# A change to a kernel

A Trainium2 kernel in raw Bass. Each change is traced through the code before it is run; then its result is given, and at the end why.

## The inputs

From the reference program:

~~~python
kernel_name = 'mk_lm_tower_d1_tok_ids768_r4_87e100'
~~~

The reference program's inputs, by name, type and shape:

~~~text
x: int32 [8, 1024]
mask_BS_i2_0: int32 [8, 1024]
L0_tok_token_table: float32 [8000, 192]
L0_tok_segm_table: float32 [3, 192]
L0_attn_qkv_weight: float32 [576, 192]
L0_attn_proj_weight: float32 [192, 192]
L0_ffn_w1: float32 [768, 192]
L0_ffn_b1: float32 [768]
L0_ffn_alpha_w1: float32 [768]
L0_ffn_alpha_a1: float32 [192]
L0_ffn_w2: float32 [192, 768]
L0_ffn_b2: float32 [192]
L0_ffn_alpha_w2: float32 [192]
L0_ffn_alpha_a2: float32 [768]
~~~

## The kernel

This version passes the check below. Parts that the changes do not touch are left out, as marked.

~~~python
from contextlib import ExitStack
import concourse.bass as bass
from concourse import mybir
F32 = mybir.dt.float32
F16 = mybir.dt.float16
BF16 = mybir.dt.bfloat16
I32 = mybir.dt.int32
ALU = mybir.AluOpType
ACT = mybir.ActivationFunctionType
X = mybir.AxisListType.X
P = 128
B, SEQ = 8, 1024
C = 192
H, D = 12, 16
HID = 768
TB = SEQ // P
TH = TB // 2
NQ = TH * P
HALVES = 2 * B
KC = C // 2
HB = HID // P
WB = 3 * C // KC
GH = 4
HG = H // GH
VE = D + 1
VW = H * VE + 2 * D - VE
GROUPS = 2 * H
UNITS = HG * TB
EPS = 1e-5
QN, QP = -8.0, 7.0
GELU_CLIP = 10.0
ROUND = 1.5 * 2.0 ** 23
MAGIC = float(0x5F3759DF)
QK_SCALE = 64.0
# ... lines 35 to 56 stand in the diff
; D2
# ... lines 58 to 90 stand in the diff
    with ctx:
        def sb(name, shape, dt=F32):
            return ctx.enter_context(nc.sbuf_tensor(name, shape, dt))
        def sem(name):
            return ctx.enter_context(nc.semaphore(name))
        h_all = sb("h_all", [P, B * TB * C])
        probs = sb("probs", [P, 2, GH, NQ])
        qT = sb("qT", [P, 2, H // 2, SEQ], F16)
        kA = sb("kA", [P, 2, H // 2, SEQ], F16)
        kB = sb("kB", [P, 2, H // 2, SEQ], F16)
        v_sb = sb("v_sb", [P, 2, TB, VW])
        o_nat = sb("o_nat", [P, TH, C])
        hT = sb("hT", [KC, TH, 2, P])
# ... lines 104 to 106 left out
        hq = sb("hq", [P, HB, NQ], BF16)
        sq = sb("sq", [P, 2, 2 * C])
        hn, oT = o_nat, hT
        qk = [o_nat[:, 2 * t:2 * t + 2].rearrange("p t c -> p (t c)") for t in range(2)]
# ... lines 111 to 115 left out
        xqT = stack_f[0:KC, 0:2 * NQ].bitcast(BF16).rearrange("p (k n) -> p k n", k=2)
# ... lines 117 to 126 left out
        wmean = sb("wmean", [KC, 2, GROUPS])
        wpT = sb("wpT", [KC, 2, C])
        w1T = sb("w1T", [KC, 2, HID], BF16)
        w2T = sb("w2T", [P, HB, C], BF16)
        a1, ia1, a2, ia2 = (sb(n, [P, 1]) for n in ("a1", "ia1", "a2", "ia2"))
        bound, qlo, qhi = (sb(n, [P, 1]) for n in ("bound", "qlo", "qhi"))
        aw1_sb, iaw1, s1_sb, b1_sb = (sb(n, [P, HB]) for n in ("aw1_sb", "iaw1", "s1_sb", "b1_sb"))
        aw2c, iaw2 = sb("aw2c", [KC, 2]), sb("iaw2", [KC, 2])
        s2_row, b2_row = sb("s2_row", [P, C]), sb("b2_row", [P, C])
        ident = sb("ident", [P, P])
        ident_h = sb("ident_h", [P, P], F16)
        ident_b = sb("ident_b", [P, P], BF16)
        idx_in = sb("idx_in", [P, 2, B, TB], I32)
# ... lines 140 to 163 stand in the diff
            sem(n) for n in ("scores_mm", "exp_done", "heads_mm", "heads_out"))
        squared, summed = sem("squared"), sem("summed")
        out_ready, stored = sem("out_ready"), sem("stored")
        job_mm = {k: sem(f"{k}_mm") for k in PER_HALF}
        job_out = {k: sem(f"{k}_out") for k in PER_HALF}
        def nth(half, t, per):
            return half * per + (t + 1)
        def out_count(job, half):
            kind, t = job
            return (half * PER_HALF[kind] + (t + 1)) * EVACS.get(kind, 1)
        def h_tile(half, t):
            return h_all[:, bass.ds(half * (TH * C) + t * C, C)]
        def bank(job):
            return ps_j[:, bank_of(job), :]
        def bank16(job, dt):
# ... lines 179 to 186 stand in the diff
                    one(2 + k, turn * 4 + (2 + k), turn * 2 + (1 + k // 2))
            for s in range(HALVES - 2, HALVES + 2):
                one(s, s, s // 2)
        block = ctx.enter_context(nc.Block())
        @block.sync
        def _(sp):
            sp.dma_start(idx_in[:, 0], x_tok.rearrange("b (p j) -> p b j", j=TB)).then_inc(idx_loaded, 16)
            sp.dma_start(idx_in[:, 1], x_seg.rearrange("b (p j) -> p b j", j=TB)).then_inc(idx_loaded, 16)
            pos_v = pos.rearrange("(p j) c -> p (j c)", j=TB)
            def load_pos(b):
                sp.dma_start(h_all[:, b * TB * C:(b + 1) * TB * C], pos_v).then_inc(pos_loaded, 16)
                sp.wait_ge(pos_loaded, 16 * (b + 1))
# ... lines 199 to 206 stand in the diff
                if not job_runs("Y", s0):
                    return
                y = job_half("Y", s)
                sp.wait_ge(out_ready, nth(y, 0, 1))
                sp.dma_start(out_rows[:, bass.ds(b - 1, 1), s0 % 2 * TH * C:(s0 % 2 + 1) * TH * C],
# ... lines 212 to 214 left out
            sp.wait_ge(stored, 16 * HALVES)
        @block.gpsimd
        def _(pool):
            def gather(table, which, half, done):
                for j in range(TH):
                    t = half * TH + j
                    nc.gpsimd.indirect_dma_start(
                        out=h_all[:, t * C:(t + 1) * C], out_offset=None, in_=table,
                        in_offset=bass.IndirectOffsetOnAxis(ap=idx[:, which, t:t + 1], axis=0),
                        compute_op=ALU.add).then_inc(done, 16)
            for m in (ident, ident_h, ident_b):
                nc.gpsimd.memset(m[:], 0.0).then_inc(pool_step, 1)
            for n, m in enumerate((ident, ident_h, ident_b)):
# ... lines 228 to 258 stand in the diff
                    pool.wait_ge(job_out["B"], nth(half, t, TH))
                    if job_half("B", s0) or t >= 2:
                        pool.wait_ge(summed, half * TH + (t - 1))
                    nc.gpsimd.tensor_tensor(sq[:, t % 2], qk[t], qk[t], ALU.mult).then_inc(squared, 1)
            def add_result(s0, s):
# ... lines 264 to 266 left out
                pool.wait_ge(job_out["Y"], nth(y, TH - 1, TH))
                nc.gpsimd.tensor_tensor(y_sb, y_sb, b2_row[:].unsqueeze(1).broadcast_to([P, TH, C]),
                                        ALU.add).then_inc(pool_step, 1)
                pool.wait_ge(pool_step, y + 4)
                hv = h_all[:, bass.ds(y * (TH * C), TH * C)]
                nc.gpsimd.tensor_tensor(hv, hv, gelu_f[:, TH * C:2 * TH * C],
                                        ALU.add).then_inc(out_ready, 1)
# ... lines 274 to 278 left out
        def _(act):
            act.dma_start(aa1_in, aa1.unsqueeze(0).broadcast_to([P, C])).then_inc(aw_loaded, 16)
            act.dma_start(aa2_in, aa2.unsqueeze(0).broadcast_to([P, HID])).then_inc(aw_loaded, 16)
            act.dma_start(aw1_sb[:], aw1.rearrange("(p j) -> p j", j=HB)).then_inc(aw_loaded, 16)
            act.dma_start(b1_sb[:], b1.rearrange("(p j) -> p j", j=HB)).then_inc(aw_loaded, 16)
            act.dma_start(aw2c[:], aw2.rearrange("(p r) -> p r", r=2)).then_inc(aw_loaded, 16)
# ... lines 285 to 303 stand in the diff
                if j == 0 and job_runs("Y", s0):
                    act.wait_ge(out_ready, nth(job_half("Y", s), 0, 1))
                nc.scalar.activation(gelu[:, j], bank(("X", j)), ACT.Gelu, bias=b1_sb[:, j:j + 1],
                                     scale=s1_sb[:, j:j + 1]).then_inc(job_out["X"], 1)
# ... lines 308 to 311 left out
            def one(s0, s, b):
                for u in range(UNITS):
                    work = UNIT_WORK[u]
                    if u == X_UNIT and job_runs("X", s0):
                        for j in range(HB):
                            gelu_out(s0, s, j)
                    for pair in range(2):
# ... lines 319 to 328 stand in the diff
            steps = {"done": 0, "turns": 0}
            def link(ins):
                steps["done"] += 1
                ins.then_inc(dve_step, 1)
                dve.wait_ge(dve_step, steps["turns"] + steps["done"])
            ts = nc.vector.tensor_scalar
            tt = nc.vector.tensor_tensor
# ... lines 336 to 345 left out
            def norm_stats(which, half):
                gate()
                for t in range(TH):
                    last = nc.vector.bn_stats(st[:, which, t], h_tile(half, t))
                link(last)
                gate()
                for t in range(TH):
                    last = nc.vector.bn_aggr(mv[:, which, t], st[:, which, t])
                link(last)
                link(ts(vn[:, which], mv[:, which, :, 1], EPS, None, ALU.add))
            def norm_roots(s0):
                lo = 0 if job_runs("P", s0) else 1
                hi = 2 if job_runs("H", s0) else 1
                if lo < hi:
                    rsqrt(rn[:, lo:hi], vn[:, lo:hi], wn[:, lo:hi])
            def first_norm(s0, s):
                half = job_half("N", s)
                for t in range(TH):
                    ts(hn[:, t], h_tile(half, t), mv[:, 0, t, 0:1], rn[:, 0, t:t + 1],
                       ALU.subtract, ALU.mult).then_inc(hn_ready, 1)
# ... lines 366 to 374 stand in the diff
                nc.vector.tensor_reduce(vq[:, t], sq[:, t % 2].rearrange("p (g d) -> p g d", d=D),
                                        X, ALU.add).then_inc(summed, 1)
            def qk_roots(s0, s):
                dve.wait_ge(summed, nth(job_half("B", s), TH - 1, TH))
                link(ts(vq[:], vq[:], 1.0 / (D * QK_SCALE ** 2), EPS / QK_SCALE ** 2, ALU.mult, ALU.add))
                rsqrt(rq[:], vq[:], wq_[:])
            def split_qk(s0, s, t):
                half, h0 = job_half("D", s), job_half("D", s0)
                g = lambda a: a.rearrange("p (g d) -> p g d", d=D)
                if TH * h0 + t:
                    dve.wait_ge(stack_ready, half * TH + t)
                link(tt(g(qkn), g(qk[t]), rq[:, t, 0:GROUPS].unsqueeze(2).broadcast_to([P, GROUPS, D]), ALU.mult))
                if t == 0 and job_runs("X", s0):
                    dve.wait_ge(job_mm["X"], nth(job_half("X", s), HB - 1, HB))
                if TH * h0 + t >= 2:
                    dve.wait_ge(job_mm["E"], half * TH + (t - 1))
                for n, (hi, lo) in enumerate((((0, 2, 1), (2, 4, 1)), ((0, 4, 2), (1, 4, 2)))):
                    src = qkn[:, n * C:(n + 1) * C].rearrange("p (h d) -> p h d", d=D)
                    src = src.unsqueeze(2).broadcast_to([P, H, 2, D])
                    part = stack[:, t % 2, n]
                    high = part[:, :, hi[0]:hi[1]:hi[2], :]
                    nc.vector.tensor_copy(high, src).then_inc(dve_step, 1)
                    steps["done"] += 1
                dve.wait_ge(dve_step, steps["turns"] + steps["done"])
                for n, (hi, lo) in enumerate((((0, 2, 1), (2, 4, 1)), ((0, 4, 2), (1, 4, 2)))):
                    src = qkn[:, n * C:(n + 1) * C].rearrange("p (h d) -> p h d", d=D)
                    src = src.unsqueeze(2).broadcast_to([P, H, 2, D])
                    part = stack[:, t % 2, n]
                    high = part[:, :, hi[0]:hi[1]:hi[2], :]
                    last = tt(part[:, :, lo[0]:lo[1]:lo[2], :], src, high, ALU.subtract)
                last.then_inc(stack_ready, 1)
# ... lines 406 to 408 left out
            def second_norm(s0, s):
                half = job_half("I", s)
                link(ts(ra2[:], rn[:, 1], ia1[:], None, ALU.mult))
                for t in range(TH):
                    last = ts(xf[:, t], h_tile(half, t), mv[:, 1, t, 0:1], ra2[:, t:t + 1],
                              ALU.subtract, ALU.mult)
                link(last)
                quantise(xq, xf, xf, QN, QP).then_inc(xq_ready, 1)
            def quantise_gelu(s0, s, t):
                dve.wait_ge(job_out["X"], nth(job_half("X", s), t, HB))
                link(ts(gelu[:, t], gelu[:, t], ia2[:], qlo[:], ALU.mult, ALU.max))
                link(ts(gelu[:, t], gelu[:, t], qhi[:], ROUND, ALU.min, ALU.add))
                ts(hq[:, t], gelu[:, t], ROUND, None, ALU.subtract).then_inc(hq_ready, 1)
            def job_result(s0, s, kind, t):
                if not job_runs(kind, s0):
                    return
# ... lines 425 to 445 stand in the diff
                    if h0 or t:
                        dve.wait_ge(job_out["F"], half * TH + t)
# ... lines 448 to 476 stand in the diff
                    link(ts(a[:], a[:], 1.0 / n, None, ALU.mult))
                    link(nc.vector.reciprocal(ia[:], a[:]))
                link(ts(bound[:], ia2[:], -GELU_CLIP, None, ALU.mult))
                link(stt(out=bound[:], in0=ia2[:], scalar=GELU_CLIP, in1=bound[:], op0=ALU.mult, op1=ALU.max))
                link(ts(qhi[:], bound[:], QP, None, ALU.min))
                link(ts(qlo[:], bound[:], -1.0, QN, ALU.mult, ALU.max))
                link(ts(s1_sb[:], aw1_sb[:], a1[:], None, ALU.mult))
# ... lines 484 to 495 stand in the diff
                last = nc.vector.tensor_copy(wT[:, :, 2 * C:3 * C],
                                             ps_j[0:KC, 2, 0:2 * C].rearrange("p (k c) -> p k c", k=2))
                link(last)
                nc.vector.tensor_copy(wpT[:], ps_o[0:KC, 0:2 * C].rearrange("p (k c) -> p k c", k=2))
                for k in range(2):
# ... lines 501 to 550 stand in the diff
                steps["turns"] = turn * LINKS_PER_TURN
                for k in range(4):
                    one(2 + k, turn * 4 + (2 + k))
            assert steps["done"] - before == LINKS_PER_TURN, steps["done"] - before
            steps["turns"] = ((B - 2) // 2 - 1) * LINKS_PER_TURN
            for s in range(HALVES - 2, HALVES + 2):
                one(s, s)
        @block.tensor
        def _(pe):
# ... lines 560 to 566 stand in the diff
                        nc.tensor.transpose(ps_j[0:KC, k, r * KC:(r + 1) * KC], wq_nat[:, r, cols], ident[0:KC, 0:KC])
                    for r in range(2):
                        nc.tensor.transpose(ps_j[0:KC, 2, k * C + r * KC:k * C + (r + 1) * KC],
                                            wq_nat[:, 4 + r, cols], ident[0:KC, 0:KC])
                    for r in range(2):
# ... lines 572 to 595 stand in the diff
                    if j % 2 == 0 and (u or attends(s0 - 1)):
                        pe.wait_ge(exp_done, 2 * UNITS * s + (2 * u - 1 + j // 2))
                    head = GH * group + j
                    k = kA if head % 2 == 0 else kB
                    last = mm(ps_s[:, j], k[:, par, head // 2, m * P:(m + 1) * P],
                              qT[:, par, head // 2, nh * NQ:(nh + 1) * NQ], start=True, stop=True)
                    if j % 2:
                        last.then_inc(scores_mm, 1)
            def heads(s0, s, u):
                par = s0 // 2 % 2
                group, m = divmod(u, TB)
                if u == 0 and s0 % 2 == 0:
                    pe.wait_ge(job_out["C"], (s + 2) * TH)
# ... lines 609 to 611 left out
                for j in range(GH):
                    last = mm(ps_o[32 * j:32 * j + 2 * D, :], v_sb[:, par, m, (GH * group + j) * VE:(GH * group + j) * VE + 2 * D],
                              probs[:, u % 2, j], start=(m == 0), stop=(m == TB - 1))
                last.then_inc(heads_mm, 1)
            def job(s0, s, kind, t):
                if not job_runs(kind, s0):
                    return
                half, h0 = job_half(kind, s), job_half(kind, s0)
                prior = job_before((kind, t), s0)
                if prior:
                    (pk, pt), back = prior
                    pe.wait_ge(job_out[pk], out_count((pk, pt), job_half(pk, s - back)))
                ps = bank((kind, t))
                if kind == "A":
                    pe.wait_ge(hn_ready, nth(half, t, TH))
                    for k in range(2):
                        last = nc.tensor.transpose(ps[0:KC, k * P:(k + 1) * P], hn[:, t, k * KC:(k + 1) * KC], ident[:])
                if kind == "B":
                    pe.wait_ge(job_out["A"], nth(half, t, TH))
                if kind in "BC":
                    lo, hi = (0, 2 * C) if kind == "B" else (2 * C, 3 * C)
                    for k in range(2):
                        last = mm(ps[:, 0:hi - lo], hT[:, t, k], wT[:, k, lo:hi], start=(k == 0), stop=(k == 1))
                if kind in "DE":
                    pe.wait_ge(stack_ready, nth(half, t, TH))
                    for i in range(H // 2):
                        src = stack[:, t % 2, "DE".index(kind), 2 * i:2 * i + 2].rearrange("p h a d -> p (h a d)")
                        last = nc.tensor.transpose(bank16((kind, t), F16)[:, i * P:(i + 1) * P], src, ident_h[:])
                if kind == "F":
                    if t == 0:
                        pe.wait_ge(heads_out, nth(half, HG - 1, HG))
                    for g in range(HG):
                        last = nc.tensor.transpose(ps[:, g * P:(g + 1) * P], o_sb[:, g, t * P:(t + 1) * P], ident[:])
                if kind == "G":
                    pe.wait_ge(job_out["F"], nth(half, t, TH))
                    for k in range(2):
                        last = nc.tensor.transpose(ps[0:KC, k * P:(k + 1) * P], o_nat[:, t, k * KC:(k + 1) * KC], ident[:])
                if kind == "H":
                    pe.wait_ge(job_out["G"], nth(half, t, TH))
                    for k in range(2):
                        last = mm(ps[:, 0:C], oT[:, t, k], wpT[:, k], start=(k == 0), stop=(k == 1))
                if kind == "I":
                    if t == 0:
                        pe.wait_ge(xq_ready, nth(half, 0, 1))
                    for k in range(2):
                        last = nc.tensor.transpose(bank16((kind, t), BF16)[0:KC, k * P:(k + 1) * P],
                                                   xq[:, t, k * KC:(k + 1) * KC], ident_b[:])
                if kind == "X":
                    if t == 0:
# ... lines 661 to 666 stand in the diff
                    for j in range(HB):
                        last = mm(ps[:, 0:C], hq[:, j, t * P:(t + 1) * P], w2T[:, j], start=(j == 0), stop=(j == HB - 1))
                last.then_inc(job_mm[kind], 1)
            def one(s0, s, b):
                for u in range(UNITS):
# ... lines 672 to 678 left out
                        heads(s0, s, u - 1)
                    elif not u and attends(s0 - 1):
                        heads(s0 - 1, s - 1, UNITS - 1)
                    for kind, t in second:
# ... lines 683 to 688 stand in the diff
        'L0_attn_proj_weight', 'L0_ffn_w1', 'L0_ffn_b1', 'L0_ffn_alpha_w1', 'L0_ffn_alpha_a1',
        'L0_ffn_w2', 'L0_ffn_b2', 'L0_ffn_alpha_w2', 'L0_ffn_alpha_a2']
def positions():
    import numpy as np
    at = np.arange(SEQ, dtype=np.float32)[:, None]
# ... lines 694 to 711 left out
~~~

## The check

Each version is built for the chip and then run in the instruction-level simulator with its race detector on. The run must end, and the outputs must be finite and agree with the reference within bounds. A version can fail by a data race, a semaphore race, a deadlock, NaN or inf, wrong values, a read of memory that it has not written, or a refusal by the build. The simulator fills memory that was never written with NaN and refuses most reads of bytes that still belong to an earlier tile. The race detector takes semaphore waits and drains, with what follows from them, as order. Queue order serves between TensorE's matmuls and transposes, except in the row-tile case below; on another engine it does not order a compute instruction's write after an earlier compute instruction's read, whatever the distance. It also counts as data races, when nothing orders them, two engines on one PSUM bank and 32-partition quadrant, reads included; two matmuls from different row tiles of one tiling mode into one bank and quadrant; and two Pool instructions in which different Q7 cores both read or both write the same 16 partitions, the cores being counted from each operand's start partition. A wait on an engine's compute instruction covers its earlier compute instructions. Most reads of SBUF or PSUM bytes last written under another tensor's name are refused, padding included.

## Change 1, to the kernel above

~~~diff
--- before.py
+++ after.py
@@ -35,22 +35,22 @@
 SCORE_SCALE = D ** -0.5 / QK_SCALE ** 2
 PLAN = """
 Y0 ; Y1
-Y2 ; Y3
+Y2 ; Y3 w0
 F0 ; F1
 F2 ; F3 G0
 G1 P0 ; G2
 G3 H0 ; H1
 H2 ; H3 l0
-;
-; R0 m0 N0
+W0 W1 W2 ;
+W3 W4 W5 ; R0 m0 N0
 ;
 ;
 ; I0 I1
 I2 I3 A0 ; A1 A2
-X0 X1 B0 ; A3 B1 X2 X3 r0 B2 X4 X5 r1 B3 C0 C1 C2 r2 r3 S0 n0
+A3 X0 X1 B0 ; B1 X2 X3 r0 B2 X4 X5 r1 B3 C0 C1 C2 r2 r3 S0 n0
 ;
-C3 n1 x0 ;
-; x1
+C3 ;
+; n1 x0 x1
 ; D0
 E0 n2 ; D1
 x2 E1 n3 ;
@@ -58,33 +58,45 @@
 E2 x3 ; D3
 E3 x4 x5 ;
 """
-JOB_KINDS = "ABCDEFGHIXY"
+JOB_KINDS = "ABCDEFGHIWXY"
 UNIT_WORK = [[[(w[0], int(w[1])) for w in half.split()] for half in line.split(";")]
              for line in PLAN.strip().split("\n")]
 UNIT_WORK += [[[], []]] * (UNITS - len(UNIT_WORK))
-WORK = [w for unit in UNIT_WORK for part in unit for w in part]
-JOBS = [w for w in WORK if w[0] in JOB_KINDS]
+JOBS = [w for unit in UNIT_WORK for part in unit for w in part if w[0] in JOB_KINDS]
 X_UNIT = next(u for u, unit in enumerate(UNIT_WORK) if ("X", 0) in unit[0])
+FIRST_PLAN = """
+P0 R0 N0 A0 A1 A2 A3 P0' R0' B0 B1 r0 B2 r1 B3 r2 C0 C1 r3 S0 n0 C2 C3
+D0 n1 E0 N0' D1 E1 n2 A0' D2 E2 n3 A1' A2' A3' D3 E3
+B0' r0' B1' r1' B2' r2' B3' r3' C0' C1' S0' n0' C2' D0' E0' n1' C3' D1' E1' n2' D2' E2' n3' D3' E3'
+"""
+FIRST_WORK = [(w[0], int(w[1]), -1 if w[2:] else -2) for w in FIRST_PLAN.split()]
 BANKS = 3
-ACT_SQUARES = (-2, -1, 0)
 IN_TURN = [w for w in JOBS if w[0] not in "XB"]
-LAG = {**dict.fromkeys("PNABCDE", 2), **dict.fromkeys("FGHIX", -1), "Y": -2}
-PER_HALF = {**dict.fromkeys("ABCDEFGHIY", TH), "X": HB}
+LAG = {**dict.fromkeys("PNABCDE", 2), **dict.fromkeys("FGHIX", -1), "Y": -2, "W": 0}
+PER_HALF = {**dict.fromkeys("ABCDEFGHIY", TH), **dict.fromkeys("XW", HB)}
 EVACS = {"E": 2}
 def job_half(kind, s):
     return s + LAG[kind]
 def job_runs(kind, s0):
-    return 0 <= job_half(kind, s0) < HALVES
+    return s0 == 0 if kind == "W" else 0 <= job_half(kind, s0) < HALVES
 def bank_of(job):
     kind, t = job
     return {"X": t % 2, "B": 2}[kind] if kind in "XB" else IN_TURN.index(job) % BANKS
+def jobs_of(s0):
+    if s0 < 0:
+        return [((kind, t), s) for kind, t, s in FIRST_WORK if kind in JOB_KINDS]
+    return [(job, s0) for job in JOBS if job_runs(job[0], s0)]
 def job_before(job, s0):
-    at = JOBS.index(job)
-    for back in (0, 1):
-        for other in reversed(JOBS[:at] if back == 0 else JOBS):
-            if bank_of(other) == bank_of(job) and job_runs(other[0], s0 - back):
-                return other, back
+    earlier = jobs_of(s0)
+    earlier = earlier[:earlier.index((job, s0))]
+    if s0 >= 0:
+        earlier = jobs_of(s0 - 1) + earlier
+    for other, s in reversed(earlier):
+        if bank_of(other) == bank_of(job):
+            return other, s0 - s
     return None
+def copied_by_act(kind, part, s0):
+    return kind == "D" or s0 < 0 and (kind in "ABC" or (kind, part) == ("E", 1))
 def layer(nc, x_tok, x_seg, tok_table, seg_table, w_qkv, w_proj, w1, b1, aw1, aa1, w2, b2, aw2, aa2,
           pos, out):
     ctx = ExitStack()
@@ -140,24 +152,22 @@
         idx_f = sb("idx_f", [P, 2, B, TB])
         idx = sb("idx", [P, 2, B * TB], I32)
         start_f = probs[:].rearrange("p a g n -> p (a g n)")
-        hq_f = hq[:].rearrange("p j n -> p (j n)")
         wq_nat = start_f[0:KC, 0:WB * C].rearrange("p (r c) -> p r c", c=C)
         wp_nat = start_f[0:KC, WB * C:(WB + 2) * C].rearrange("p (r c) -> p r c", c=C)
         aa1_in = start_f[:, (WB + 2) * C:(WB + 3) * C]
         aa2_in = start_f[:, (WB + 3) * C:(WB + 3) * C + HID]
         w1_nat = gelu_f[:, 0:HB * C].rearrange("p (j c) -> p j c", c=C)
         w2_nat = gelu_f[0:KC, HB * C:HB * C + 2 * HID].rearrange("p (r h) -> p r h", h=HID)
-        w1_q = hq_f[:, 0:HB * C].rearrange("p (j c) -> p j c", c=C)
-        w2_q = hq_f[0:KC, HB * C:HB * C + 2 * HID].rearrange("p (r h) -> p r h", h=HID)
         ps_s = ctx.enter_context(nc.psum_tensor("ps_s", [P, GH, NQ], F32))
         ps_o = ctx.enter_context(nc.psum_tensor("ps_o", [P, NQ], F32))
         ps_j = ctx.enter_context(nc.psum_tensor("ps_j", [P, BANKS, 512], F32))
         idx_loaded, w_loaded, aw_loaded = sem("idx_loaded"), sem("w_loaded"), sem("aw_loaded")
-        pos_loaded = sem("pos_loaded")
+        pos_loaded, ffn_loaded = sem("pos_loaded"), sem("ffn_loaded")
         seg_added, tok_added = ([sem(f"{n}{i}") for i in range(2)] for n in ("seg_added", "tok_added"))
         idx_ready, ident_ready, filled = sem("idx_ready"), sem("ident_ready"), sem("filled")
         pool_step, dve_step = sem("pool_step"), sem("dve_step")
-        weights_q, weights_mm, weights_ready = sem("weights_q"), sem("weights_mm"), sem("weights_ready")
+        weights_mm, weights_ready = sem("weights_mm"), sem("weights_ready")
+        ones_written, ffn_quantised = sem("ones_written"), sem("ffn_quantised")
         hn_ready, stack_ready, xq_ready, hq_ready = (
             sem(n) for n in ("hn_ready", "stack_ready", "xq_ready", "hq_ready"))
         scores_mm, exp_done, heads_mm, heads_out = (
@@ -179,8 +189,31 @@
             return ps_j[:, bank_of(job), :].bitcast(dt)
         def attends(s0):
             return 0 <= s0 < HALVES
+        def copies(s0, s, kind, t):
+            if kind not in "ABCDEGI":
+                return []
+            half0 = job_half(kind, s0)
+            tile, par = half0 % 2 * TH + t, half0 // 2 % 2
+            ps, ps16 = bank((kind, t)), bank16((kind, t), BF16 if kind == "I" else F16)
+            two = lambda a: a[0:KC, 0:2 * P].rearrange("p (k n) -> p k n", k=2)
+            six = lambda a: a[:, 0:H // 2 * P].rearrange("p (i n) -> p i n", n=P)
+            here = slice(tile * P, (tile + 1) * P)
+            if kind in "AG":
+                return [((hT if kind == "A" else oT)[:, t], two(ps))]
+            if kind == "B":
+                return [(qk[t], ps[:, 0:2 * C])]
+            if kind == "C":
+                return [(v_sb[:, par, tile, 0:H * VE].rearrange("p (h e) -> p h e", e=VE)[:, :, 0:D],
+                         ps[:, 0:C].rearrange("p (h d) -> p h d", d=D))]
+            if kind == "D":
+                return [(qT[:, par, :, here], six(ps16))]
+            if kind == "E":
+                return [(kA[0:P // 2, par, :, here], six(ps16[0:P // 2])),
+                        (kB[P // 2:P, par, :, here], six(ps16[P // 2:P]))]
+            if kind == "I":
+                return [(xqT[:, :, t * P:(t + 1) * P], two(ps16))]
         def halfsteps(eng, one):
-            for s in range(-2, 2):
+            for s in range(2):
                 one(s, s, s // 2)
             with eng.Fori(0, (B - 2) // 2) as turn:
                 for k in range(4):
@@ -199,8 +232,8 @@
             load_pos(0)
             sp.dma_start(wq_nat, w_qkv.rearrange("(r p) c -> p r c", p=KC)).then_inc(w_loaded, 16)
             sp.dma_start(wp_nat, w_proj.rearrange("(r p) c -> p r c", p=KC)).then_inc(w_loaded, 16)
-            sp.dma_start(w1_nat, w1.rearrange("(p j) c -> p j c", j=HB)).then_inc(w_loaded, 16)
-            sp.dma_start(w2_nat, w2.rearrange("(p r) h -> p r h", r=2)).then_inc(w_loaded, 16)
+            sp.dma_start(w1_nat, w1.rearrange("(p j) c -> p j c", j=HB)).then_inc(ffn_loaded, 16)
+            sp.dma_start(w2_nat, w2.rearrange("(p r) h -> p r h", r=2)).then_inc(ffn_loaded, 16)
             for b in range(1, B):
                 load_pos(b)
             def one(s0, s, b):
@@ -228,31 +261,38 @@
                 pool.wait_ge(pool_step, n + 1)
                 nc.gpsimd.affine_select(out=m[:], in_=m[:], compare_op=ALU.not_equal, fill=1.0, base=0,
                                         pattern=[[-1, P]], channel_multiplier=1).then_inc(ident_ready, 1)
-            def fill(n, dst, value):
+            def fill(n, dst):
                 if n == 0:
                     pool.wait_ge(ident_ready, 3)
                 else:
                     pool.wait_ge(filled, n)
-                nc.gpsimd.memset(dst, value).then_inc(filled, 1)
-            def constant_parts(b):
-                fill(3 * b, kA[P // 2:P, b].bitcast(F32), 0.0)
-                fill(3 * b + 1, kB[0:P // 2, b].bitcast(F32), 0.0)
-                fill(3 * b + 2, v_sb[:, b], 1.0)
+                nc.gpsimd.memset(dst.bitcast(F32), 0.0).then_inc(filled, 1)
+            def zero_parts(b):
+                fill(2 * b, kA[P // 2:P, b])
+                fill(2 * b + 1, kB[0:P // 2, b])
+            def add_segments(half):
+                pool.wait_ge(pos_loaded, 16 * (half // 2 + 1))
+                gather(seg_table, 1, half, seg_added[half % 2])
+            def add_tokens(half):
+                pool.wait_ge(seg_added[half % 2], 16 * TH * (half // 2 + 1))
+                if half >= 2:
+                    pool.wait_ge(tok_added[half % 2], 16 * TH * (half // 2))
+                gather(tok_table, 0, half, tok_added[half % 2])
             pool.wait_ge(idx_ready, 1)
-            for half in range(HALVES + 1):
-                if half < HALVES:
-                    pool.wait_ge(pos_loaded, 16 * (half // 2 + 1))
-                    gather(seg_table, 1, half, seg_added[half % 2])
-                    if half < 2:
-                        constant_parts(half)
-                if half:
-                    prior = half - 1
-                    pool.wait_ge(seg_added[prior % 2], 16 * TH * (prior // 2 + 1))
-                    if prior >= 2:
-                        pool.wait_ge(tok_added[prior % 2], 16 * TH * (prior // 2))
-                    gather(tok_table, 0, prior, tok_added[prior % 2])
+            for half in range(2):
+                add_segments(half)
+            pool.wait_ge(idx_ready, 2)
+            for half in range(2):
+                add_tokens(half)
+            for b in range(2):
+                zero_parts(b)
+            for half in range(2, HALVES):
+                add_segments(half)
+                if half > 2:
+                    add_tokens(half - 1)
+            add_tokens(HALVES - 1)
             def square(s0, s):
-                if not job_runs("B", s0) or s0 in ACT_SQUARES:
+                if not job_runs("B", s0) or s0 == 0:
                     return
                 half = job_half("B", s)
                 for t in range(TH):
@@ -285,19 +325,25 @@
             act.dma_start(s2_row[:], aw2.unsqueeze(0).broadcast_to([P, C])).then_inc(aw_loaded, 16)
             act.dma_start(b2_row[:], b2.unsqueeze(0).broadcast_to([P, C])).then_inc(aw_loaded, 16)
             act.wait_ge(weights_ready, 1)
+            def copy_out(s0, s, kind, t):
+                for part, (dst, src) in enumerate(copies(s0, s, kind, t)):
+                    if not copied_by_act(kind, part, s0):
+                        continue
+                    half = job_half(kind, s)
+                    if kind == "B" and job_half("B", s0):
+                        act.wait_ge(stack_ready, nth(half - 1, t, TH))
+                    if kind == "C" and t == 0:
+                        act.wait_ge(ones_written, 1)
+                    act.wait_ge(job_mm[kind], nth(half, t, TH))
+                    nc.scalar.activation(dst, src, ACT.Copy).then_inc(job_out[kind], 1)
             def square(s0, s, t):
                 half = job_half("B", s)
                 act.wait_ge(job_out["B"], nth(half, t, TH))
+                if half and t == 0:
+                    act.wait_ge(stack_ready, nth(half - 1, TH - 1, TH))
                 if job_half("B", s0) or t >= 2:
                     act.wait_ge(summed, half * TH + (t - 1))
                 nc.scalar.activation(sq[:, t % 2], qk[t], ACT.Square).then_inc(squared, 1)
-            def q_out(s0, s, t):
-                p0 = job_half("D", s0)
-                tile = p0 % 2 * TH + t
-                act.wait_ge(job_mm["D"], nth(job_half("D", s), t, TH))
-                nc.scalar.activation(qT[:, p0 // 2 % 2, :, tile * P:(tile + 1) * P],
-                                     bank16(("D", t), F16)[:, 0:H // 2 * P].rearrange("p (i n) -> p i n", n=P),
-                                     ACT.Copy).then_inc(job_out["D"], 1)
             def gelu_out(s0, s, j):
                 half = job_half("X", s)
                 act.wait_ge(job_mm["X"], nth(half, j, HB))
@@ -319,10 +365,14 @@
                         if attends(s0):
                             exps(s0, s, u, pair)
                         for kind, t in work[pair]:
-                            if kind == "B" and s0 in ACT_SQUARES:
+                            if kind == "B" and s0 == 0:
                                 square(s0, s, t)
                             if kind == "D" and job_runs("D", s0):
-                                q_out(s0, s, t)
+                                copy_out(s0, s, kind, t)
+            for kind, t, s in FIRST_WORK:
+                copy_out(s, s, kind, t)
+                if kind == "B":
+                    square(s, s, t)
             halfsteps(act, one)
         @block.vector
         def _(dve):
@@ -366,9 +416,13 @@
             def quantise(dst, src, tmp, lo, hi):
                 link(ts(tmp, src, lo, hi, ALU.max, ALU.min))
                 return ts(dst, tmp, ROUND, -ROUND, ALU.add, ALU.add)
-            def copy_out(job, half, dst, src):
-                dve.wait_ge(job_mm[job[0]], nth(half, job[1], PER_HALF[job[0]]))
-                nc.vector.tensor_copy(dst, src).then_inc(job_out[job[0]], 1)
+            def quantise_ffn(s0):
+                dve.wait_ge(ffn_loaded, 16 * 2)
+                for nat, ia, n in ((w1_nat, iaw1, HB), (w2_nat, iaw2, 2)):
+                    for j in range(n):
+                        last = ts(nat[:, j], nat[:, j], ia[:, j:j + 1], None, ALU.mult)
+                    link(last)
+                    quantise(nat, nat, nat, QN, QP).then_inc(ffn_quantised, 1)
             def squares_sum(s0, s, t):
                 half = job_half("B", s)
                 dve.wait_ge(squared, nth(half, t, TH))
@@ -425,21 +479,21 @@
                 half, h0 = job_half(kind, s), job_half(kind, s0)
                 job = (kind, t)
                 ps = bank(job)
-                tile = h0 % 2 * TH + t
-                par = h0 // 2 % 2
-                if kind == "A":
-                    copy_out(job, half, hT[:, t], ps[0:KC, 0:2 * P].rearrange("p (k n) -> p k n", k=2))
-                if kind == "B":
-                    copy_out(job, half, qk[t], ps[:, 0:2 * C])
-                if kind == "C":
-                    if t == 0 and h0 in (0, 2):
-                        dve.wait_ge(filled, 3 * (h0 // 2 + 1))
-                    copy_out(job, half, v_sb[:, par, tile, 0:H * VE].rearrange("p (h e) -> p h e", e=VE)[:, :, 0:D],
-                             ps[:, 0:C].rearrange("p (h d) -> p h d", d=D))
-                if kind == "E":
-                    for lo, dst in ((0, kA), (P // 2, kB)):
-                        copy_out(job, half, dst[lo:lo + P // 2, par, :, tile * P:(tile + 1) * P],
-                                 bank16(job, F16)[lo:lo + P // 2, 0:HB * P].rearrange("p (i n) -> p i n", n=P))
+                for part, (dst, src) in enumerate(copies(s0, s, kind, t)):
+                    if copied_by_act(kind, part, s0):
+                        continue
+                    dve.wait_ge(job_mm[kind], nth(half, t, TH))
+                    nc.vector.tensor_copy(dst, src).then_inc(job_out[kind], 1)
+                if kind == "W":
+                    dve.wait_ge(job_mm["W"], t + 1)
+                    if t < 3:
+                        nc.vector.tensor_copy(
+                            w1T[:, :, 2 * t * P:2 * (t + 1) * P],
+                            ps[0:KC, :].rearrange("p (k n) -> p k n", k=2)).then_inc(job_out["W"], 1)
+                    else:
+                        nc.vector.tensor_copy(
+                            w2T[:, 2 * (t - 3):2 * (t - 2)].rearrange("p j (c r) -> p j c r", r=2),
+                            ps[:, 0:2 * C].rearrange("p (j r c) -> p j c r", j=2, r=2)).then_inc(job_out["W"], 1)
                 if kind == "F":
                     dve.wait_ge(job_mm["F"], nth(half, t, TH))
                     heads = ps[:, 0:H * 2 * D].rearrange("p (h e) -> p h e", e=2 * D)
@@ -448,29 +502,24 @@
                     link(nc.vector.reciprocal(rsum[:], heads[:, :, D]))
                     tt(o_nat[:, t].rearrange("p (h d) -> p h d", d=D), heads[:, :, 0:D],
                        rsum[:].unsqueeze(2).broadcast_to([P, H, D]), ALU.mult).then_inc(job_out["F"], 1)
-                if kind == "G":
-                    copy_out(job, half, oT[:, t], ps[0:KC, 0:2 * P].rearrange("p (k n) -> p k n", k=2))
                 if kind == "H":
                     dve.wait_ge(job_mm["H"], nth(half, t, TH))
                     tt(h_tile(half, t), ps[:, 0:C], h_tile(half, t), ALU.add).then_inc(job_out["H"], 1)
                     if t == TH - 1:
                         dve.wait_ge(job_out["H"], nth(half, t, TH))
-                if kind == "I":
-                    copy_out(job, half, xqT[:, :, t * P:(t + 1) * P],
-                             bank16(job, BF16)[0:KC, 0:2 * P].rearrange("p (k n) -> p k n", k=2))
                 if kind == "Y":
                     dve.wait_ge(job_mm["Y"], nth(half, t, TH))
                     if h0 >= 1 and t == 0:
                         dve.wait_ge(out_ready, nth(half - 1, 0, 1))
                     tt(y_sb[:, t], ps[:, 0:C], s2_row[:], ALU.mult).then_inc(job_out["Y"], 1)
             def start():
+                nc.vector.memset(v_sb[:], 1.0).then_inc(ones_written, 1)
                 dve.wait_ge(idx_loaded, 32)
-                for w, rows in ((0, tok_table.shape[0]), (1, seg_table.shape[0])):
+                for w, rows in ((1, seg_table.shape[0]), (0, tok_table.shape[0])):
                     link(ts(idx_f[:, w], idx_in[:, w], 0.0, float(rows), ALU.is_lt, ALU.mult))
                     link(tt(idx_f[:, w], idx_f[:, w], idx_in[:, w], ALU.add))
-                    last = ts(idx[:, w], idx_f[:, w].rearrange("p b j -> p (b j)"), 0.0, float(rows - 1),
-                              ALU.max, ALU.min)
-                last.then_inc(idx_ready, 1)
+                    ts(idx[:, w], idx_f[:, w].rearrange("p b j -> p (b j)"), 0.0, float(rows - 1),
+                       ALU.max, ALU.min).then_inc(idx_ready, 1)
                 dve.wait_ge(aw_loaded, 16 * 7)
                 for a, ia, src, n in ((a1, ia1, aa1_in, C), (a2, ia2, aa2_in, HID)):
                     link(nc.vector.tensor_reduce(a[:], src, X, ALU.add))
@@ -484,12 +533,6 @@
                 link(ts(s2_row[:], s2_row[:], a2[:], None, ALU.mult))
                 link(nc.vector.reciprocal(iaw1[:], aw1_sb[:]))
                 link(nc.vector.reciprocal(iaw2[:], aw2c[:]))
-                dve.wait_ge(w_loaded, 16 * 4)
-                for nat, q, ia, n in ((w1_nat, w1_q, iaw1, HB), (w2_nat, w2_q, iaw2, 2)):
-                    for j in range(n):
-                        last = ts(nat[:, j], nat[:, j], ia[:, j:j + 1], None, ALU.mult)
-                    link(last)
-                    quantise(q, nat, nat, QN, QP).then_inc(weights_q, 1)
                 dve.wait_ge(weights_mm, 1)
                 for k in range(2):
                     last = nc.vector.tensor_copy(wT[:, k, 0:2 * C], ps_j[0:KC, k, 0:2 * C])
@@ -501,50 +544,47 @@
                     g = wT[:, k, 0:2 * C].rearrange("p (g d) -> p g d", d=D)
                     link(nc.vector.tensor_reduce(wmean[:, k], g, X, ALU.add))
                     link(ts(wmean[:, k], wmean[:, k], -1.0 / D, None, ALU.mult))
-                    link(tt(g, g, wmean[:, k].unsqueeze(2).broadcast_to([KC, GROUPS, D]), ALU.add))
-                dve.wait_ge(weights_mm, 2)
-                for k in range(2):
-                    nc.vector.tensor_copy(w1T[:, k], ps_s[0:KC, k].bitcast(BF16)[:, 0:HID])
-                for lo, n in ((0, 4), (4, 2)):
-                    for j in range(n):
-                        last = nc.vector.tensor_copy(
-                            w2T[:, lo + j].rearrange("p (c r) -> p c r", r=2),
-                            ps_s[:, 2 + lo // 4].bitcast(BF16)[:, j * C:(j + 1) * C].rearrange("p (r c) -> p c r", r=2))
-                link(last)
-                nc.vector.tensor_copy(a1[:], a1[:]).then_inc(weights_ready, 1)
+                    tt(g, g, wmean[:, k].unsqueeze(2).broadcast_to([KC, GROUPS, D]),
+                       ALU.add).then_inc(weights_ready, 1)
+            def work(s0, s, kind, t):
+                if kind == "P" and job_runs("P", s0):
+                    p = job_half("P", s)
+                    dve.wait_ge(tok_added[s0 % 2], (p - s0 % 2 + 2) * (TH * 8))
+                    norm_stats(0, p)
+                elif kind == "l" and job_runs("H", s0):
+                    norm_stats(1, job_half("H", s))
+                elif kind == "R":
+                    norm_roots(s0)
+                elif kind == "N" and job_runs("N", s0):
+                    first_norm(s0, s)
+                elif kind == "m" and job_runs("I", s0):
+                    second_norm(s0, s)
+                elif kind == "r" and job_runs("B", s0):
+                    squares_sum(s0, s, t)
+                elif kind == "S" and job_runs("B", s0):
+                    qk_roots(s0, s)
+                elif kind == "n" and job_runs("D", s0):
+                    split_qk(s0, s, t)
+                elif kind == "x" and job_runs("X", s0):
+                    quantise_gelu(s0, s, t)
+                elif kind == "w" and s0 == 0:
+                    quantise_ffn(s0)
+                elif kind in job_out:
+                    job_result(s0, s, kind, t)
             def one(s0, s):
                 for u in range(UNITS):
-                    for n, work in enumerate(UNIT_WORK[u]):
+                    for n, unit_part in enumerate(UNIT_WORK[u]):
                         if n == 1 and u % TB == 0:
                             if u == 0 and attends(s0 - 1):
                                 head_outputs(s0 - 1, s - 1, HG - 1)
                             elif u and attends(s0):
                                 head_outputs(s0, s, u // TB - 1)
-                        for kind, t in work:
-                            if kind == "P" and job_runs("P", s0):
-                                p = job_half("P", s)
-                                dve.wait_ge(tok_added[s0 % 2], (p - s0 % 2 + 2) * (TH * 8))
-                                norm_stats(0, p)
-                            elif kind == "l" and job_runs("H", s0):
-                                norm_stats(1, job_half("H", s))
-                            elif kind == "R":
-                                norm_roots(s0)
-                            elif kind == "N" and job_runs("N", s0):
-                                first_norm(s0, s)
-                            elif kind == "m" and job_runs("I", s0):
-                                second_norm(s0, s)
-                            elif kind == "r" and job_runs("B", s0):
-                                squares_sum(s0, s, t)
-                            elif kind == "S" and job_runs("B", s0):
-                                qk_roots(s0, s)
-                            elif kind == "n" and job_runs("D", s0):
-                                split_qk(s0, s, t)
-                            elif kind == "x" and job_runs("X", s0):
-                                quantise_gelu(s0, s, t)
-                            elif kind in job_out:
-                                job_result(s0, s, kind, t)
+                        for kind, t in unit_part:
+                            work(s0, s, kind, t)
             start()
-            for s in range(-2, 2):
+            for kind, t, s in FIRST_WORK:
+                work(s, s, kind, t)
+            for s in range(2):
                 one(s, s)
             before = steps["done"]
             with dve.Fori(0, (B - 2) // 2) as turn:
@@ -560,7 +600,7 @@
             mm = nc.tensor.matmul
             def start():
                 pe.wait_ge(ident_ready, 3)
-                pe.wait_ge(w_loaded, 16 * 4)
+                pe.wait_ge(w_loaded, 16 * 2)
                 for k in range(2):
                     cols = slice(k * KC, (k + 1) * KC)
                     for r in range(4):
@@ -572,24 +612,13 @@
                         last = nc.tensor.transpose(ps_o[0:KC, k * C + r * KC:k * C + (r + 1) * KC],
                                                    wp_nat[:, r, cols], ident[0:KC, 0:KC])
                 last.then_inc(weights_mm, 1)
-                pe.wait_ge(weights_q, 2)
-                for k in range(2):
-                    for j in range(HB):
-                        nc.tensor.transpose(ps_s[0:KC, k].bitcast(BF16)[:, j * P:(j + 1) * P],
-                                            w1_q[:, j, k * KC:(k + 1) * KC], ident_b[:])
-                for j in range(HB):
-                    for r in range(2):
-                        at = j % 4 * C + r * KC
-                        last = nc.tensor.transpose(ps_s[:, 2 + j // 4].bitcast(BF16)[:, at:at + KC],
-                                                   w2_q[:, r, j::HB], ident_b[0:KC, 0:KC])
-                last.then_inc(weights_mm, 1)
-                pe.wait_ge(weights_ready, 1)
+                pe.wait_ge(weights_ready, 2)
             def scores(s0, s, u):
                 par, nh = s0 // 2 % 2, s0 % 2
                 group, m = divmod(u, TB)
                 if u == 0 and nh == 0:
                     if s0 <= 2:
-                        pe.wait_ge(filled, 3 * (s0 // 2 + 1))
+                        pe.wait_ge(filled, 2 * (s0 // 2 + 1))
                     pe.wait_ge(job_out["D"], (s + 2) * TH)
                     pe.wait_ge(job_out["E"], (s + 2) * TH * 2)
                 for j in range(GH):
@@ -661,6 +690,15 @@
                         pe.wait_ge(job_out["I"], nth(half, TH - 1, TH))
                     for k in range(2):
                         last = mm(ps, w1T[:, k, t * P:(t + 1) * P], xqT[:, k], start=(k == 0), stop=(k == 1))
+                if kind == "W":
+                    pe.wait_ge(ffn_quantised, 1 + t // 3)
+                    for n in range(4):
+                        if t < 3:
+                            k, j = n // 2, 2 * t + n % 2
+                            last = nc.tensor.transpose(ps[0:KC, n * P:(n + 1) * P], w1_nat[:, j, k * KC:(k + 1) * KC], ident[:])
+                        else:
+                            j, r = 2 * (t - 3) + n // 2, n % 2
+                            last = nc.tensor.transpose(ps[:, n * KC:(n + 1) * KC], w2_nat[:, r, j::HB], ident[0:KC, 0:KC])
                 if kind == "Y":
                     if t == 0:
                         pe.wait_ge(hq_ready, nth(half, HB - 1, HB))
@@ -683,6 +721,9 @@
                         if kind in job_mm:
                             job(s0, s, kind, t)
             start()
+            for kind, t, s in FIRST_WORK:
+                if kind in JOB_KINDS:
+                    job(s, s, kind, t)
             halfsteps(pe, one)
 LINKS_PER_TURN = 4 * 60
 _INS = ['x', 'mask_BS_i2_0', 'L0_tok_token_table', 'L0_tok_segm_table', 'L0_attn_qkv_weight',
~~~

### Trace

1. Hunks in order.
- PLAN: adds `w0` and `W0`..`W5`, moves A3, C3, n1, x0.
- Constants: FIRST_PLAN/FIRST_WORK for half-steps -2 and -1; `LAG` and `PER_HALF` gain W; `job_before` searches `jobs_of`; new `copied_by_act`.
- Buffers: `w1_q`, `w2_q` removed; semaphores `ffn_loaded`, `ones_written`, `ffn_quantised` added, `weights_q` removed.
- `copies(...)` gathers the PSUM evacuations; `halfsteps` starts at 0.
- sync: w1, w2 loads increment `ffn_loaded`.
- Pool: only kA/kB zeros, 2 fills per parity; gathers reordered.
- ACT: `copy_out`, `square`, a FIRST_WORK loop.
- DVE: `quantise_ffn`, W evacuation, `v_sb` memset, `idx_ready` twice, `weights_ready` twice, FIRST_WORK loop.
- PE: W jobs, FIRST_WORK loop, new wait counts.

2. Banks. `IN_TURN.index(job) % 3`: Y, F, G, H take indices 0-15, W0-W5 16-21, I 22-25, A0-A3 26-29 (banks 2,0,1,2), C0-C3 30-33 (0,1,2,0). Then D0 34 (1), E0 35 (2), D1 36 (0), E1 37 (1), D2 38 (2), E2 39 (0), D3 40 (1), E3 41 (2). B is always bank 2, and X0 to X5 alternate 0,1.

3. W jobs. Is the layout that of the old code? For t<3, `k, j = n // 2, 2 * t + n % 2`; column blocks are k=0 with j=2t, 2t+1, then k=1, so the view `(k n)` with n=256 matches `w1T[:, :, 2*t*P:2*(t+1)*P]`. For t≥3, four [128,96] blocks fill 384 columns as (j r c), copied to (c r). Operands are fp32 with fp32 `ident` and an fp32 bank. `1 + t // 3` gives 1,1,1,2,2,2 against two increments. Closes.

4. Are the weights in `gelu_f` overwritten before W reads them? w1 and w2 take columns 0..2687. GELU output first appears when X runs: `LAG` -1, so s0=1. Y runs from s0=2 and `second_norm` from s0=1. Some alias definitions (lines 111-126) are left out, but qk and qkn are live beside GELU output in the steady plan. W5 is evacuated by DVE in unit 8 of s0=0. No printed conflict.

5. Weight semaphores. `weights_ready` gets 2 increments, k=0 and k=1. PE waits for 2 before using `wT`. ACT waits for 1, but reads no `wT`; its constants were linked earlier. Closes.

6. `v_sb`. DVE memsets all of it and increments `ones_written`; ACT's C copy at t=0 waits for it. At s0=0, DVE copies C itself, after linked waits that cover the memset. PE's `job_out["C"]` wait for 8 covers the ones. Closes.

7. Pool. `filled` is awaited at 2 for parity 0 and 4 for parity 1, matching `fill(2*b)`, `fill(2*b+1)`. Tokens for half 0 need `seg_added[0]` ≥ 64, and half 2's segment gathers are issued only later, so 64 is unambiguous. `idx_ready` 1 then 2 follows segment then token indices. Closes.

8. DVE's link count. `quantise_ffn` runs only at s0==0, before `before = steps["done"]`, so the loop's 240 links are unaffected by it. Closes.

9. hn against qk. `hn` and qk[0], qk[1] share `o_nat`. N0' follows n0 and n1 on DVE, and `link(tt(g(qkn), ...))` waits for those reads. B0' on ACT waits `job_mm["B"]`, which covers the earlier A' transposes on PE. Closes.

10. E evacuation in the start. `copied_by_act` returns true for `("E", 1)` at s0<0, so DVE copies part 0 (partitions 0-63) and ACT part 1 (64-127). Both do `.then_inc(job_out[kind], 1)` on the one semaphore `job_out["E"]`. The quadrants differ, so the two reads do not collide. But does a count of that semaphore still say which copies are done? With one engine doing both parts, counts come in order; here two independent engines count up.

11. First waiter. PE's FIRST order is D0 E0 D1 E1 A0' D2 ... A0' is in bank 2 and its `job_before` is E0: from s0=-1, back = -1+2 = 1, so `out_count(("E", 0), 0)` = (0*4+1)*2 = 2. PE waits `job_out["E"] >= 2`. E1 has already been issued before this wait, so up to four increments are possible: DVE E0, ACT E0, DVE E1, ACT E1. DVE E0 plus DVE E1 reaches 2 with ACT's E0 copy still reading bank 2.

12. Does something else force ACT's E0 copy before that? E1's own bank is 1, prior D0: it waits `job_out["D"] >= 1`. ACT's order is D0, E0 part 1, D1, E1 part 1, so D0's completion says nothing of E0. D1 is bank 0, prior C3, an earlier ACT copy. A0' also waits `hn_ready` 5, from DVE's N0', which waits for no ACT copy of E. DVE's E1 waits only `job_mm["E"] >= 2`. `stack_ready` comes from DVE. Nothing orders ACT's E0 copy before the wait passes.

13. Consequence. The engines are independent and synchronise only by semaphores, as the Trainium skill's overview page states. A0' writes bank 2, partitions 0-95, while ACT may read partitions 64-127 of it: quadrant 2 is shared, so a bank conflict is possible behind the same wait. ACT's increment for E0 and DVE's for E1 are unordered, and either can be the second one: a wait that different increments can meet.

14. Other E waits. A1' waits 6 with only E0-E2 issued, six increments in all: unambiguous. A2' waits 4 after that. B0' waits 8 of 8. In the second half D2' waits 10, but D1' waited for C3', an ACT copy after E0' part 1, so that one closes. D3' waits 12 for E1'. E2' is issued and DVE's three plus ACT's E0' make 8+4 = 12 without ACT's E1'; E2' waited only D1', which ACT does before E1'. A second ambiguous wait.

15. The change of engine on A, B and C at s0=0. Increments 1-8 come from ACT, later ones from DVE, but PE has waited for the eighth before issuing the next half's matmuls (A by B', B and C by bank reuse or `heads`). Those stay ordered. Scores at s0=0 wait E ≥ 16, exactly all copies of halves 0 and 1.

16. Weighing. The W path, `v_sb`, gathers and weight counts hold. The split of E between DVE and ACT on one counter leaves A0''s wait for 2 open to DVE E0+E1, independent of exact timing as an ordering fact. The bank-2 overwrite is its possible consequence, and depends on ACT lagging. The semaphore itself is met first, so the forecast is a semaphore race, with a PSUM data race next likeliest.

Verdict before the run: it fails with a semaphore race (chance of passing: 12 in 100).

### Result

The version failed with a semaphore race.

~~~text
SemaphoreRace: DVE (I-2566) increments semaphore 146:E_out from 2 to 3 and is not ordered after PE (I-5544)'s wait for it >= 2, which can be met by Activation (I-860) (incremented it to 2) and also by this update: on hardware the wait may pass after either.
~~~

## Trying a fix

Step 11 found it: on `E_out`, Activation's E0 copy made 2, while DVE's E1 copy, here 2 to 3, could equally meet PE's A0' wait. `copied_by_act` splits E; giving both parts to DVE orders every count, also D3''s wait for 12 from step 14.

~~~diff
--- before.py
+++ after.py
@@ -97,5 +97,5 @@
     return None
 def copied_by_act(kind, part, s0):
-    return kind == "D" or s0 < 0 and (kind in "ABC" or (kind, part) == ("E", 1))
+    return kind == "D" or s0 < 0 and kind in "ABC"
 def layer(nc, x_tok, x_seg, tok_table, seg_table, w_qkv, w_proj, w1, b1, aw1, aa1, w2, b2, aw2, aa2,
           pos, out):
~~~

With DVE making both E copies of a tile, `job_out["E"]` climbs in one engine's order for the whole run, so each wait names finished copies; the totals 2 per tile and 16 before the first scores stay. The extra DVE copy waits only for `job_mm["E"]`, already awaited by its first part, so no cycle and no link is added. The main risk is a later fault the race hid, perhaps in aliases on left-out lines. Chance of passing: 80 in 100.

The patched version passed the check.

The pass confirms that one counter driven by one engine clears the race, and D3' is covered by the same line; the patched version was not run on a chip. It cures the fault. Every printed increment of `job_out["E"]` now comes from DVE, so the counts name finished copies. Given up is the overlap of ACT with DVE on E in the first plan. ACT keeps A, B, C and D there. The argument `part` of `copied_by_act` is now unused.

## Why change 1 failed

For a wait for at least a count, an increment that it did not count but that could replace one that it counted is safe only if ordered after the wait or after the increments that it counted; the message reports an update ordered after neither. Before the change DVE made both E copies in its own order.

A chip can be harmed: A0' could write partitions 0-95 of bank 2 while ACT still reads 64-127. The Trainium skill's PSUM page says such a shared bank and quadrant raises `PSUM_COLLISION` and corrupts reads.

The trace in hindsight. The forecast was right, and steps 10 to 12 decided it. Step 1 has one slip that did not affect the forecast: C3 keeps its place in `PLAN`, and of the four entries it names only A3, n1 and x0 move. Step 4 leans on left-out alias lines.

Step 14 clears D2' by the ACT side alone; the DVE side also closes, since D1' waits for `stack_ready` 6, which follows DVE's E0'. Its second ambiguous wait, D3' for 12, recounts correctly: 8, ACT's E0', and DVE's E0', E1' and E2'. It was not seen as a failure. The result settles the doubt over A0', but not whether ACT ever lags enough to collide.

To carry over. When a change splits the increments of one counting semaphore between two engines, check for each intermediate wait whether a later increment from one engine can replace the other engine's missing one.
